# A change to a kernel

A Trainium2 kernel in raw Bass for eight cores. Each change is traced through the code before it is run; then its result is given, and at the end why.

## The inputs

From the reference program:

~~~python
kernel_name = 'mk_macaron_d1_jaxref_1024_391525'
def setup_inputs(seed: int = 0):
    np.random.seed(seed)
    _w = jnp.asarray
    def _L0_attn_setup():
        import jax, jax.numpy as jnp
        import numpy as np
        H = 16
        WIN = 256
        key = jax.random.key(seed)
        k1, k2, k3, k4 = jax.random.split(key, 4)
        B, N, C = (2, 4096, 1024)
        x = jax.random.normal(k1, (B, N, C), dtype=jnp.float32)
        w_qkv = jax.random.normal(k2, (C, 3 * C), dtype=jnp.float32) * 0.02
        w_proj = jax.random.normal(k3, (C, C), dtype=jnp.float32) * 0.02
        b_proj = jax.random.normal(k4, (C,), dtype=jnp.float32) * 0.02
        return {'x': x, 'w_qkv': w_qkv, 'w_proj': w_proj, 'b_proj': b_proj}
    _L0_attn_in = _L0_attn_setup()
    def _L0_ffn_setup():
        import jax, jax.numpy as jnp
        import numpy as np
        B, S, H, E = (4, 2048, 1024, 8)
        key = jax.random.key(seed)
        k1, k2, k3 = jax.random.split(key, 3)
        scale_w = 1.0 / np.sqrt(H)
        return {'x': jax.random.normal(k1, (B, S, H), dtype=jnp.float32), 'router_w': jax.random.normal(k2, (H, E), dtype=jnp.float32) * scale_w, 'router_b': jnp.zeros((E,), dtype=jnp.float32), 'expert_w': jax.random.normal(k3, (E, H, H), dtype=jnp.float32) * scale_w, 'expert_b': jnp.zeros((E, H), dtype=jnp.float32)}
    _L0_ffn_in = _L0_ffn_setup()
    _d = {
        "L0_attn_x": _L0_attn_in["x"],
        "L0_attn_w_qkv": _L0_attn_in["w_qkv"],
        "L0_attn_w_proj": _L0_attn_in["w_proj"],
        "L0_attn_b_proj": _L0_attn_in["b_proj"],
        "L0_ffn_router_w": _L0_ffn_in["router_w"],
        "L0_ffn_router_b": _L0_ffn_in["router_b"],
        "L0_ffn_expert_w": _L0_ffn_in["expert_w"],
        "L0_ffn_expert_b": _L0_ffn_in["expert_b"],
    }
    _x0 = _d["L0_attn_x"]
    _d["L0_attn_x"] = jax.random.normal(jax.random.fold_in(jax.random.key(seed), 1), (32, 2048, 1024), dtype=_x0.dtype)
    del _x0
    return _d
~~~

## The kernel

This version passes the check below. Parts that the changes do not touch are left out, as marked.

~~~python
import numpy as np
import concourse.bass as bass
import concourse.mybir as mybir
from concourse.bass_utils import run_bass_kernel_spmd
F32 = mybir.dt.float32
BF16 = mybir.dt.bfloat16
U32 = mybir.dt.uint32
I32 = mybir.dt.int32
AF = mybir.ActivationFunctionType
ALU = mybir.AluOpType
AX = mybir.AxisListType
B_TOT, S, DM = 32, 2048, 1024
H, DH = 16, 64
NCORE = 8
NSEQ = B_TOT // NCORE
NB = S // 128
NBLK = NSEQ * NB
KC = DM // 128
NE = 8
EPS = 1e-5
NT = NSEQ * S
BAT = 4
NBAT = NBLK // BAT
NPAGE = NBLK + NE - 1
FAR = 1.0e9
LAG = 3
U0, U1 = -20, 4 * NBLK + 15
def chunks_of(b):
    return [c for c in range(3) if 0 <= b % NB + c - 1 < NB]
# ... lines 30 to 38 left out
        for half, at in ((0, LAG + 4), (1, LAG + 5)):
# ... lines 40 to 42 left out
UNITS = fill_units()
UNIT_AT = {(kind, which): i for i, (_, kind, which) in enumerate(UNITS)}
BY_ACT = [0]
BY_DVE = [0]
# ... lines 47 to 49 left out
def units_of(u):
    return [i for i, x in enumerate(UNITS) if x[0] == u]
STEP_UNITS = {u: units_of(u) for u in range(U0, U1)}
class Queue:
    def __init__(self, eng):
        self.e = eng
        self.seen = {}
    def wait_ge(self, sem, n):
        if n > self.seen.get(sem.name, 0):
            self.e.wait_ge(sem, n)
            self.seen[sem.name] = n
    def landed(self, sems, i):
        if i >= 0:
            self.wait_ge(sems[i % len(sems)], 16 * (i // len(sems) + 1))
    def landed_upto(self, sems, n):
        for j in range(len(sems)):
            done = len(range(j, n, len(sems)))
            self.wait_ge(sems[j], 16 * done)
class K:
    pass
def const_layout():
    at, out = 0, {}
    for name, n in (("desc", BAT * NE), ("tri", 72), ("p128", 1), ("evec", NE), ("eps", 1),
                    ("ln2", 1), ("zero", 1)):
        out[name] = (at, at + n)
        at += n
    return out, at
CONST, NCONST = const_layout()
def build_nc():
    nc = bass.Bass("TRN2", target_bir_lowering=False)
    k = K()
    k.x_d = nc.dram_tensor("x", [NT, DM], F32, kind="ExternalInput").ap()
    k.y_d = nc.dram_tensor("y", [NT, DM], F32, kind="ExternalOutput").ap()
    k.wqkv_d = nc.dram_tensor("wqkv", [128, KC, 3 * DM], F32, kind="ExternalInput").ap()
    k.wproj_d = nc.dram_tensor("wproj", [128, KC, DM], F32, kind="ExternalInput").ap()
    k.bproj_d = nc.dram_tensor("bproj", [1, DM], F32, kind="ExternalInput").ap()
    k.rw_d = nc.dram_tensor("rw", [128, KC, NE], F32, kind="ExternalInput").ap()
    k.rb_d = nc.dram_tensor("rb", [1, NE], F32, kind="ExternalInput").ap()
    k.ew_d = nc.dram_tensor("ew", [16, 128, NE, 512], F32, kind="ExternalInput").ap()
    k.eb_d = nc.dram_tensor("eb", [2, NE * 512], F32, kind="ExternalInput").ap()
    k.cf_d = nc.dram_tensor("cf", [128, NCONST], F32, kind="ExternalInput").ap()
    k.cb_d = nc.dram_tensor("cb", [128, 640], BF16, kind="ExternalInput").ap()
    k.xs_d = nc.dram_tensor("xs", [NPAGE * 128, DM], BF16, kind="ExternalOutput").ap()
    k.ys_d = nc.dram_tensor("ys", [NPAGE * 128, DM], BF16, kind="ExternalOutput").ap()
    k.x2_d = nc.dram_tensor("x2", [NT, DM], BF16, kind="ExternalOutput").ap()
    k.tab_d = nc.dram_tensor("tab", [2, 128], U32, kind="ExternalOutput").ap()
    held = []
    def sb(name, shape, dtype):
        t = nc.sbuf_tensor(name, shape, dtype)
        held.append(t)
        return t.__enter__()
    def drop(n):
        while len(held) > n:
            held.pop().__exit__(None, None, None)
    def sem(name):
        s = nc.semaphore(name)
        held.append(s)
        return s.__enter__()
    def sems(name, n):
        return [sem(f"{name}{i}") for i in range(n)]
    k.cf = sb("cf_sb", [128, NCONST], F32)
# ... lines 111 to 114 left out
    k.slot = sb("slot", [128, 2, NBLK], U32)
    k.gate = sb("gate", [128, 2, NBLK], F32)
    k.tabcol = sb("tabcol", [128, 2], U32)
    k.tabrow = sb("tabrow", [1, 2, 128], U32)
# ... lines 119 to 126 left out
    k.b4 = sb("b4", [128, 4], F32)
# ... lines 128 to 146 left out
    k.nmin = sb("nmin", [128, 4, 4], F32)
    k.sums = sb("sums", [128, 4, 4], F32)
    k.rec = sb("rec", [128, 4, 4], F32)
    shared = len(held)
    k.wk = [sb(f"wk{i}", [128, NE * 512], BF16) for i in range(16)]
    k.eb = [sb(f"eb{i}_sb", [128, NE * 512], BF16) for i in range(2)]
    k.xsT = sb("xsT", [128, 3, KC, 128], BF16)
    k.yst = sb("yst", [128, 3, DM], BF16)
    k.xa = sb("xa", [128, 3, DM], F32)
    k.xna = sb("xna", [128, 8, DM], BF16)
    k.xnaT = sb("xnaT", [128, 2, KC, 128], BF16)
    drop(len(held) - 3)
    k.x2c = sb("x2c", [128, 3, DM], BF16)
    k.yg = sb("yg", [128, 3, DM], BF16)
    k.yo = sb("yo", [128, 3, DM], F32)
    drop(shared)
    k.wqk = sb("wqk", [128, KC, 2 * DM], BF16)
    k.wv = sb("wv", [128, KC, DM], BF16)
    k.wp = sb("wp", [128, KC, DM], BF16)
    k.kT = sb("kT", [128, KC, 6 * 128], BF16)
    k.qT = sb("qT", [128, KC, 6 * 128], BF16)
    k.v = sb("vtok", [128, 8, DM], BF16)
    k.xnT = sb("xnT", [128, 2, KC, 256], BF16)
    k.p = sb("p", [128, 4, 4 * 384], BF16)
    k.pT = sb("pT", [128, 4, 12, 128], BF16)
    k.aT = sb("aT", [128, 2, KC, 128], BF16)
    k.x1 = sb("x1", [128, 8, DM], BF16)
    k.ysg = sb("ysg", [128, 2, DM], BF16)
    k.xb = sb("xb", [128, 2, DM], F32)
    k.xn2 = sb("xn2", [128, 2, DM], BF16)
    k.xn3 = sb("xn3", [128, 8, DM], BF16)
    k.xn3T = sb("xn3T", [128, 2, KC, 128], BF16)
    drop(shared)
    ps = nc.psum_tensor("PS", [128, 4096], F32)
    held.append(ps)
    k.ps = ps.__enter__()
    k.s_c = sems("const", 5)
    k.s_eb = sems("expert_bias", 2)
    k.s_wk = sems("expert_w", 16)
# ... lines 186 to 190 left out
    k.s_ys = sems("ys_out", 3)
    k.s_tab = sems("tab", 4)
    k.s_g = sems("ysg_in", 2)
    k.s_xb = sems("xb_in", 2)
    k.s_x2T = sems("xn2_T", 2)
    k.s_x3T = sems("xn3_T", 2)
    k.s_pT = sems("p_T", 4)
    k.s_x2o = sems("x2_out", 4)
    k.s_x2i = sems("x2_in", 3)
    k.s_yg = sems("yg_in", 3)
    k.s_y = sems("y_out", 3)
    k.s_mv = sems("ln_stats", 3)
    k.s_inv = sems("ln_inv", 3)
    k.s_xn = sems("ln_done", 3)
    k.s_lg = sem("logits")
    k.s_ls = sem("logits_shifted")
    k.s_ex = sem("router_exp")
    k.s_oh = sem("one_hot")
    k.s_rk = sem("ranks")
    k.s_rt = sem("slots")
    k.s_te = sem("table")
    k.s_xl = sem("experts_done")
    k.s_bias = sem("bias_added")
    k.s_yc = sem("combined")
    k.s_x1 = sem("x1")
    k.s_xbp = sem("x1_bproj")
    k.s_u = sem("unit")
    k.s_ua = sem("unit_evicted_act")
    k.s_ud = sem("unit_evicted_dve")
    k.s_s = sem("score")
    k.s_m = sem("score_least")
    k.s_e = sem("score_exp")
    k.s_pn = sem("p_normed")
    k.s_pv = sem("pv")
# ... lines 225 to 232 left out
    return nc
def bank(k, i, off=0, width=512):
    return k.ps[:, 512 * i + off:512 * i + off + width]
def cf(k, name, p=128):
    a, b = CONST[name]
    return k.cf[0:p, a:b]
def logit_cols(m):
    return 512 * (m % 2 if m < NBAT else 7)
def rank_cols(m):
    return 512 * (2 + m % 2) if m < NBAT else 512 * 7 + 256
def pages_after(b):
    return min(NPAGE, BAT * (b // BAT + 1) + NE - 1)
def combine_plan():
    plan, done = [[] for _ in range(NPAGE)], 0
    for i in range(NPAGE):
        while done < NBLK and (pages_after(done) + 2 <= i or i == NPAGE - 1):
            plan[i].append(done)
            done += 1
            if i < NPAGE - 1:
                break
    return plan
COMBINE = combine_plan()
class ExpertOffsets:
    def __init__(self, eng):
        self.e = eng
        self.reg = eng.alloc_register("expert")
    def load(self, entry):
        self.e.reg_load(self.reg, entry)
        return self.e.snap(self.reg, min_val=0, max_val=(NE - 1) * 512)
    def give_back(self, v, aps):
        for ap in aps:
            self.e.free_register(bass.RegisterHandle(self.e.lower_ap(ap).regref, self.e.engine))
        self.e.free_register(self.e.lower_val(v * 2))
        self.e.free_register(v.val)
def tensor_program(q, k):
    t = q.e
    def logits(m, b, src):
        j = b % BAT
        if j == 0:
            q.wait_ge(k.s_rt, m - 1 if m < NBAT else m)
        at = logit_cols(m) + NE * j
        for kk in range(KC):
            i = t.matmul(k.ps[:, at:at + NE], src[:, kk, :], k.rw[:, kk, :], start=(kk == 0), stop=(kk == KC - 1))
        i.then_inc(k.s_lg, 1)
    def ranks(m):
        q.wait_ge(k.s_oh, m + 1)
        q.wait_ge(k.s_rt, m - 1)
        at = rank_cols(m)
        oh = k.oh[:, m % 2, :, :]
        tri, ones = k.cb[:, 0:128], k.cb[:, 128:256]
# ... lines 283 to 289 left out
    offsets = ExpertOffsets(t)
    def experts(c):
        q.landed(k.s_tab[2 * c + 1:2 * c + 2], 0)
        v = offsets.load(k.tabrow[0:1, c, 0:1])
        for i in range(NPAGE):
            q.landed(k.s_xsT, c * NPAGE + i)
            if i == 0:
                for j in range(16):
                    q.wait_ge(k.s_wk[j], 16 * (c + 1))
            n = c * NPAGE + i
            q.wait_ge(k.s_bias, 2 * (n - 3) + 2)
            aps = [k.wk[j][:, bass.ds(v, 512)] for j in range(16)]
            ahead = None
            for kk in range(KC):
# ... lines 304 to 306 left out
                if kk == 3 and i + 1 < NPAGE:
                    ahead = offsets.load(k.tabrow[0:1, c, i + 1:i + 2])
            m.then_inc(k.s_xl, 1)
            offsets.give_back(v, aps)
            v = ahead
    def scores(u, pair):
# ... lines 313 to 328 left out
        for at, n, j in runs:
# ... lines 330 to 336 left out
        for sub in range(2):
            at = 512 * (2 * pair + sub) + 128 * side[0]
            out = bass.AP(k.ps, at, [[4096, 128], [256, w // 128], [1, 128]])
            m = t.matmul(out, k.cb[:, 256:384], k.cb[:, a:a + w], start=False, stop=True, skip_group_check=True)
        m.then_inc(k.s_s, 1)
    def unit(i):
        _, kind, which = UNITS[i]
# ... lines 344 to 365 left out
        else:
# ... lines 367 to 369 left out
            for kk in range(KC):
                m = t.matmul(bank(k, out), k.aT[:, b % 2, kk, :], k.wp[:, kk, 512 * half:512 * half + 512],
                             start=(kk == 0), stop=(kk == KC - 1))
        m.then_inc(k.s_u, 1)
    def pv(u):
        b, qd = u // 4, u % 4
# ... lines 376 to 378 left out
        for pair in range(2):
            for j, c in enumerate(ch):
                for sub in range(2):
                    h = 4 * qd + 2 * pair + sub
                    at = 512 * 4 + 256 * (u % 2) + 128 * pair
                    m = t.matmul(k.ps[64 * sub:64 * sub + 64, at:at + 128], k.v[:, (b + c - 1) % 8, 64 * h:64 * h + 64],
                                 k.pT[:, u % 4, (2 * pair + sub) * len(ch) + j, :],
                                 start=(j == 0), stop=(j == len(ch) - 1))
        m.then_inc(k.s_pv, 1)
    for i in range(5):
        q.landed(k.s_c[i:i + 1], 0)
# ... lines 390 to 415 left out
def vector_program(q, k):
    v = q.e
    turn = [0]
    def stats(which, n, src):
        j = turn[0] = 1 - turn[0]
        v.bn_stats(k.mv6[:, j, 0:6], src[:, 0:512])
        v.bn_stats(k.mv6[:, j, 6:12], src[:, 512:1024])
        v.drain()
        q.wait_ge(k.s_inv[which] if which else k.s_xn[0], n - 1)
        v.bn_aggr(k.mva[:, which, n % 2, :], k.mv6[:, j, :]).then_inc(k.s_mv[which], 1)
    def norm(which, n, out, src):
        q.wait_ge(k.s_inv[which], n + 1)
        v.tensor_scalar(out, src, k.mva[:, which, n % 2, 0:1], k.inv[:, which, n % 2, :],
                        op0=ALU.subtract, op1=ALU.mult).then_inc(k.s_xn[which], 1)
    def route_reset():
        for x in (k.cnt, k.lim, k.cur, k.lc, k.nxt, k.te):
            v.memset(x[:, :], 0.0)
        v.drain()
    def bat(ap, n=BAT):
        p, f = ap.ap[0], ap.ap[-1]
        return bass.AP(ap.tensor, ap.offset, [list(p), [0, n], list(f)])
    def per(ap, n=NE):
        p, f = ap.ap[0], ap.ap[-1]
        return bass.AP(ap.tensor, ap.offset, [list(p), list(f), [0, n]])
    def route1(m):
        lg, oh = k.lg[:, m % 2, :, :], k.oh[:, m % 2, :, :]
        desc = cf(k, "desc")
        q.wait_ge(k.s_lg, BAT * (m + 1))
        q.wait_ge(k.s_ex, m - 1)
        at = logit_cols(m)
# ... lines 446 to 448 left out
        v.drain()
        v.tensor_tensor(lg, lg, per(k.b4[:, :]), op=ALU.subtract).then_inc(k.s_ls, 1)
        v.drain()
        v.scalar_tensor_tensor(k.key[:, :, :], lg, 0.0, desc, op0=ALU.is_ge, op1=ALU.mult)
        v.drain()
        v.tensor_reduce(k.b4[:, :], k.key[:, :, :], axis=AX.X, op=ALU.max)
        v.drain()
        v.tensor_tensor(oh, desc, per(k.b4[:, :]), op=ALU.is_equal).then_inc(k.s_oh, 1)
    def route2(m):
        c, j0 = m // NBAT, BAT * (m % NBAT)
        ex, oh = k.ex[:, m % 2, :, :], k.oh[:, m % 2, :, :]
        q.wait_ge(k.s_rk, m + 1)
        at = rank_cols(m)
# ... lines 462 to 471 left out
        v.tensor_tensor(k.pm[:, :, :], bat(k.ni[:, :], NE + 1), cf(k, "tri"), op=ALU.mult)
# ... lines 473 to 479 left out
        v.tensor_scalar(k.e8[:, 1, :], k.nb[:, 0:NE], cf(k, "p128"), None, op0=ALU.is_le)
# ... lines 481 to 483 left out
        v.scalar_tensor_tensor(k.e8[:, 1, :], k.e8[:, 0, :], cf(k, "p128"), k.e8[:, 1, :], op0=ALU.is_gt, op1=ALU.mult)
# ... lines 485 to 492 left out
        v.tensor_tensor(k.lc[:, :], k.lim[:, :], k.cur[:, :], op=ALU.add)
        v.drain()
        v.tensor_reduce(k.sf[:, :], k.s4[:, :, :], axis=AX.X, op=ALU.add)
        q.wait_ge(k.s_ex, m + 1)
        v.tensor_reduce(k.b4[:, :], ex, axis=AX.X, op=ALU.add)
        v.drain()
        v.tensor_copy(k.slot[:, c, j0:j0 + BAT], k.sf[:, :])
        v.reciprocal(k.gate[:, c, j0:j0 + BAT], k.b4[:, :]).then_inc(k.s_rt, 1)
    def table(c):
        v.tensor_tensor(k.te[:, :], k.te[:, :], cf(k, "evec"), op=ALU.mult)
        v.drain()
        v.tensor_reduce(k.tf[:, :], k.te[:, :], axis=AX.X, op=ALU.add)
        v.drain()
        v.tensor_copy(k.tabcol[:, c:c + 1], k.tf[:, :]).then_inc(k.s_te, 1)
    offsets = ExpertOffsets(v)
    def bias(c, i):
        n = c * NPAGE + i
        at = offsets.load(k.tabrow[0:1, c, i:i + 1])
        aps = [k.eb[half][:, bass.ds(at, 512)] for half in range(2)]
        q.wait_ge(k.s_xl, n + 1)
        q.landed(k.s_ys, n - 3)
        for half in range(2):
            v.tensor_tensor(k.yst[:, n % 3, 512 * half:512 * half + 512], bank(k, 2 * (n % 3) + half), aps[half],
                            op=ALU.add).then_inc(k.s_bias, 1)
        offsets.give_back(at, aps)
    def combine(b):
        q.landed(k.s_x2i, b)
        q.landed(k.s_yg, b)
        q.landed(k.s_y, b - 3)
        v.scalar_tensor_tensor(k.yo[:, b % 3, :], k.yg[:, b % 3, :], k.gate[:, 1, b:b + 1], k.x2c[:, b % 3, :],
                               op0=ALU.mult, op1=ALU.add).then_inc(k.s_yc, 1)
    def row_min(u, pair):
        w = 128 * len(chunks_of(u // 4))
        q.wait_ge(k.s_s, 2 * u + pair + 1)
        v.tensor_reduce(k.nmin[:, u % 4, 2 * pair:2 * pair + 2],
                        bass.AP(k.ps, 1024 * pair, [[4096, 128], [512, 2], [1, w]]),
                        axis=AX.X, op=ALU.min).then_inc(k.s_m, 1)
    def recip(u):
        q.wait_ge(k.s_e, 4 * u + 4)
        v.reciprocal(k.rec[:, u % 4, :], k.sums[:, u % 4, :])
        v.drain()
        w = 128 * len(chunks_of(u // 4))
        for h in range(4):
            x = k.p[:, u % 4, w * h:w * (h + 1)]
            m = v.tensor_scalar(x, x, k.rec[:, u % 4, h:h + 1], None, op0=ALU.mult)
        m.then_inc(k.s_pn, 1)
    def first_residual(b):
        q.landed(k.s_g, b)
        q.landed(k.s_xb, b)
        q.landed(k.s_x2o, b - 8)
        v.scalar_tensor_tensor(k.x1[:, b % 8, :], k.ysg[:, b % 2, :], k.gate[:, 0, b:b + 1], k.xb[:, b % 2, :],
                               op0=ALU.mult, op1=ALU.add).then_inc(k.s_x1, 1)
        v.drain()
        stats(1, b, k.x1[:, b % 8, :])
    def second_residual(b, half):
        i = UNIT_AT[("proj", (b, half))]
        q.wait_ge(k.s_u, i + 1)
        q.wait_ge(k.s_xbp, b + 1)
        x = k.x1[:, b % 8, 512 * half:512 * half + 512]
        v.tensor_tensor(x, x, bank(k, 5 + i % 2), op=ALU.add).then_inc(k.s_ud, 1)
    for i in range(5):
        q.landed(k.s_c[i:i + 1], 0)
    route_reset()
    for b in range(NBLK + 3):
        if b < NBLK:
            q.landed(k.s_xa, b)
            stats(0, b, k.xa[:, b % 3, :])
        if b >= 5 and b % 4 == 1:
            route1(b // 4 - 1)
        if b >= 6 and b % 4 == 2:
            route2(b // 4 - 1)
    v.drain()
    table(0)
    q.landed(k.s_eb[0:1], 0)
    q.landed(k.s_eb[1:2], 0)
    q.landed(k.s_tab[1:2], 0)
    for i in range(NPAGE):
        bias(0, i)
    v.drain()
    route_reset()
    for u in range(U0, U1):
# ... lines 574 to 577 left out
        for half, at in ((0, LAG + 5), (1, LAG + 6)):
# ... lines 579 to 598 left out
        if (u - 27) % 16 == 0 and 0 <= (u - 27) // 16 < NBAT:
            route2(NBAT + (u - 27) // 16)
    v.drain()
    table(1)
    q.wait_ge(k.s_eb[0], 32)
    q.wait_ge(k.s_eb[1], 32)
    q.landed(k.s_tab[3:4], 0)
    for i in range(NPAGE):
        bias(1, i)
        for b in COMBINE[i]:
            combine(b)
def scalar_program(q, k):
    a = q.e
    def ln_inv(which, n):
        j = n % 2
        q.wait_ge(k.s_mv[which], n + 1)
        a.activation(k.lnv[:, which, j, :], k.mva[:, which, j, 1:2], AF.Ln, bias=cf(k, "eps"), scale=1.0)
        a.drain()
        q.wait_ge(k.s_xn[which], n - 1)
        a.activation(k.inv[:, which, j, :], k.lnv[:, which, j, :], AF.Exp, bias=cf(k, "zero"),
                     scale=-0.5).then_inc(k.s_inv[which], 1)
    def norm0(b):
        j = b % 2
        a.activation(k.nmi[:, j, 0:1], k.mva[:, 0, j, 0:1], AF.Copy, bias=0.0, scale=-1.0)
        a.drain()
        a.activation(k.nmi[:, j, 1:2], k.nmi[:, j, 0:1], AF.Copy, bias=0.0, scale=k.inv[:, 0, j, :])
        a.drain()
        q.landed(k.s_sc[0], b - 8)
        q.landed(k.s_xaT, b - 8)
        a.activation(k.xna[:, b % 8, :], k.xa[:, b % 3, :], AF.Identity, bias=k.nmi[:, j, 1:2],
                     scale=k.inv[:, 0, j, :]).then_inc(k.s_xn[0], 1)
    def router_exp(m):
        q.wait_ge(k.s_ls, m + 1)
        q.wait_ge(k.s_rt, m - 1)
        a.activation(k.ex[:, m % 2, :, :], k.lg[:, m % 2, :, :], AF.Exp, bias=cf(k, "ln2"), scale=1.0).then_inc(k.s_ex, 1)
    def store_ys(c, i):
        n = c * NPAGE + i
        q.wait_ge(k.s_bias, 2 * n + 2)
        a.dma_start(k.ys_d[128 * i:128 * i + 128, :], k.yst[:, n % 3, :]).then_inc(k.s_ys[n % 3], 16)
    def store_y(b):
        q.wait_ge(k.s_yc, b + 1)
        a.dma_start(k.y_d[128 * b:128 * b + 128, :], k.yo[:, b % 3, :]).then_inc(k.s_y[b % 3], 16)
    def exp(u, h):
        w = 128 * len(chunks_of(u // 4))
        q.wait_ge(k.s_m, 2 * u + h // 2 + 1)
        q.landed(k.s_pT, u - 4)
        a.activation(k.p[:, u % 4, w * h:w * (h + 1)], bank(k, h, 0, w), AF.Exp, bias=k.nmin[:, u % 4, h:h + 1],
                     scale=-1.0, accum_out=k.sums[:, u % 4, h:h + 1]).then_inc(k.s_e, 1)
    def evict(i):
        _, kind, which = UNITS[i]
        if kind == "proj":
            return
        q.wait_ge(k.s_u, i + 1)
        src = bank(k, 5 + i % 2)
        if kind == "v":
            b, half = which
            q.wait_ge(k.s_pv, 4 * (b - 6))
            a.copy(k.v[:, b % 8, 512 * half:512 * half + 512], src).then_inc(k.s_ua, 1)
            return
        g, j = which
        f = 2 * (j // 2)
        at = 256 * (g % 3)
        if j % 2 == 0:
            a.activation(k.qT[:, f:f + 2, at:at + 256], src, AF.Copy, bias=0.0, scale=-0.125).then_inc(k.s_ua, 1)
        else:
            a.copy(k.kT[:, f:f + 2, at:at + 256], src).then_inc(k.s_ua, 1)
    def evict_pv(u):
        b, half = u // 4, u % 4 // 2
        q.wait_ge(k.s_pv, u + 1)
        if b >= 2:
            q.wait_ge(k.s_u, UNIT_AT[("proj", (b - 2, 1))] + 1)
        a.copy(k.aT[:, b % 2, 4 * half:4 * half + 4, :], bank(k, 4)).then_inc(k.s_at, 1)
    for i in range(5):
        q.landed(k.s_c[i:i + 1], 0)
    for b in range(NBLK + 3):
        if b < NBLK:
            ln_inv(0, b)
            norm0(b)
        if b >= 5 and b % 4 == 1:
            router_exp(b // 4 - 1)
    for i in range(NPAGE):
        store_ys(0, i)
    for u in range(U0, U1):
        here = STEP_UNITS[u]
        if 0 <= u < 4 * NBLK:
# ... lines 684 to 694 left out
        for i in here[1:]:
            evict(i)
        if (u - LAG) % 2 == 1 and 0 <= u - LAG < 4 * NBLK:
            evict_pv(u - LAG)
        if (u - 25) % 16 == 0 and 0 <= (u - 25) // 16 < NBAT:
            router_exp(NBAT + (u - 25) // 16)
    for i in range(NPAGE):
        store_ys(1, i)
        for b in COMBINE[i]:
            store_y(b)
def gpsimd_program(q, k):
    p = q.e
    def expert_weights(c, j):
        p.dma_start(k.wk[j][:, :], k.ew_d[j]).then_inc(k.s_wk[j], 16)
    def expert_biases(c):
        for j in range(2):
            p.dma_start(k.eb[j][:, :], k.eb_d[j:j + 1, :].partition_broadcast(128)).then_inc(k.s_eb[j], 16)
    def scatter(c, b, src):
        p.indirect_dma_start(k.xs_d, bass.IndirectOffsetOnAxis(k.slot[:, c, b:b + 1], 0), src,
                             None).then_inc(k.s_sc[c][b % 8], 16)
    def gather(c, b, dst, sems):
        p.indirect_dma_start(dst, None, k.ys_d,
                             bass.IndirectOffsetOnAxis(k.slot[:, c, b:b + 1], 0)).then_inc(sems[b % len(sems)], 16)
    def add_bproj(b):
        q.wait_ge(k.s_xn[1], b + 1)
        x = k.x1[:, b % 8, :]
        p.tensor_tensor(x, x, k.bproj[:, :], op=ALU.add).then_inc(k.s_xbp, 1)
    p.dma_start(k.rw[:, :, :], k.rw_d).then_inc(k.s_c[2], 16)
    p.dma_start(k.bproj[:, :], k.bproj_d[0:1, :].partition_broadcast(128)).then_inc(k.s_c[3], 16)
    expert_weights(0, 0)
    for m in range(NBAT):
        if m + 1 < 16:
            expert_weights(0, m + 1)
        if m == 0:
            expert_biases(0)
        q.wait_ge(k.s_rt, m + 1)
        for b in range(BAT * m, BAT * (m + 1)):
            scatter(0, b, k.xna[:, b % 8, :])
    q.wait_ge(k.s_xl, NPAGE)
    p.dma_start(k.wqk[:, :, 0:DM], k.wqkv_d[:, :, 0:DM]).then_inc(k.s_wb[0], 16)
    p.dma_start(k.wqk[:, :, DM:2 * DM], k.wqkv_d[:, :, DM:2 * DM]).then_inc(k.s_wb[1], 16)
    q.landed_upto(k.s_ys, NPAGE)
    for u in range(U0 - 8, U1):
        if (u + 28) % 4 == 0 and 0 <= (u + 28) // 4 < NBLK:
            b = (u + 28) // 4
            q.wait_ge(k.s_x1, b - 1)
            gather(0, b, k.ysg[:, b % 2, :], k.s_g)
            if b == 1:
                p.dma_start(k.wv[:, :, :], k.wqkv_d[:, :, 2 * DM:3 * DM]).then_inc(k.s_wb[2], 16)
            if b == 2:
                p.dma_start(k.wp[:, :, :], k.wproj_d).then_inc(k.s_wb[3], 16)
        if (u + 18) % 4 == 0 and 0 <= (u + 18) // 4 < NBLK:
            add_bproj((u + 18) // 4)
        if (u - 28) % 16 == 0 and 0 <= (u - 28) // 16 < NBAT:
            m = (u - 28) // 16
            q.wait_ge(k.s_rt, NBAT + m + 1)
            for b in range(BAT * m, BAT * (m + 1)):
                scatter(1, b, k.xn3[:, b % 8, :])
    q.wait_ge(k.s_u, len(UNITS))
    q.wait_ge(k.s_rk, 2 * NBAT)
    q.landed_upto(k.s_sc[1], NBLK)
    q.landed_upto(k.s_x2o, NBLK)
    for j in range(16):
        expert_weights(1, j)
    expert_biases(1)
    for b in range(NBLK):
        q.landed_upto(k.s_ys, NPAGE + pages_after(b))
        q.wait_ge(k.s_yc, b - 2)
        gather(1, b, k.yg[:, b % 3, :], k.s_yg)
def sync_program(q, k):
    y = q.e
    def load_xa(b):
        q.wait_ge(k.s_xn[0], b - 2)
        y.dma_start(k.xa[:, b % 3, :], k.x_d[128 * b:128 * b + 128, :]).then_inc(k.s_xa[b % 3], 16)
    def table(c):
        q.wait_ge(k.s_te, c + 1)
        y.dma_start(k.tab_d[c, :], k.tabcol[:, c:c + 1]).then_inc(k.s_tab[2 * c], 16)
        q.landed(k.s_tab[2 * c:2 * c + 1], 0)
        y.dma_start(k.tabrow[0:1, c, :], k.tab_d[c:c + 1, :]).then_inc(k.s_tab[2 * c + 1], 16)
    def page(c, i):
        n = c * NPAGE + i
        q.wait_ge(k.s_xl, n - 2)
        y.dma_start_transpose(k.xsT[:, n % 3, :, :], k.xs_d[128 * i:128 * i + 128, :]).then_inc(k.s_xsT[n % 3], 16)
    def load_xb(b):
        q.wait_ge(k.s_x1, b - 1)
        y.dma_start(k.xb[:, b % 2, :], k.x_d[128 * b:128 * b + 128, :]).then_inc(k.s_xb[b % 2], 16)
    def turn_xn2(b):
        g = b // 2
        q.wait_ge(k.s_xn[1], b + 1)
        if g >= 2:
            q.wait_ge(k.s_u, UNIT_AT[("qk", (g - 2, 7))] + 1)
        y.dma_start_transpose(k.xnT[:, g % 2, :, 128 * (b % 2):128 * (b % 2) + 128],
                              k.xn2[:, b % 2, :]).then_inc(k.s_x2T[b % 2], 16)
    def turn_xn3(b):
        q.wait_ge(k.s_xn[2], b + 1)
        q.wait_ge(k.s_lg, NBLK + b - 1)
        y.dma_start_transpose(k.xn3T[:, b % 2, :, :], k.xn3[:, b % 8, :]).then_inc(k.s_x3T[b % 2], 16)
    def turn_p(u):
        n = len(chunks_of(u // 4))
        q.wait_ge(k.s_pn, u + 1)
        q.wait_ge(k.s_pv, u - 3)
        y.dma_start_transpose(k.pT[:, u % 4, 0:4 * n, :], k.p[:, u % 4, 0:512 * n]).then_inc(k.s_pT[u % 4], 16)
    def store_x2(b):
        q.wait_ge(k.s_ud, 2 * b + 2)
        y.dma_start(k.x2_d[128 * b:128 * b + 128, :], k.x1[:, b % 8, :]).then_inc(k.s_x2o[b % 4], 16)
    y.dma_start(k.cf[:, :], k.cf_d).then_inc(k.s_c[0], 16)
    y.dma_start(k.cb[:, :], k.cb_d).then_inc(k.s_c[1], 16)
    y.dma_start(k.rb[:, :], k.rb_d[0:1, :].partition_broadcast(128)).then_inc(k.s_c[4], 16)
    load_xa(0)
    load_xa(1)
    for b in range(NBLK):
        if b + 2 < NBLK:
# ... lines 807 to 810 left out
    table(0)
    q.landed_upto(k.s_sc[0], NBLK)
    for i in range(NPAGE):
        page(0, i)
    q.wait_ge(k.s_xl, NPAGE)
    q.landed_upto(k.s_ys, NPAGE)
    for u in range(U0 - 8, U1):
        if (u + 28) % 4 == 0 and 0 <= (u + 28) // 4 < NBLK:
            load_xb((u + 28) // 4)
        if (u + 18) % 4 == 0 and 0 <= (u + 18) // 4 < NBLK:
            turn_xn2((u + 18) // 4)
        if (u - 10) % 4 == 0 and 0 <= (u - 10) // 4 < NBLK:
            store_x2((u - 10) // 4)
        if 0 <= u - 1 < 4 * NBLK:
# ... lines 825 to 827 left out
    table(1)
    q.landed_upto(k.s_sc[1], NBLK)
    q.landed_upto(k.s_x2o, NBLK)
    q.wait_ge(k.s_u, len(UNITS))
    q.wait_ge(k.s_rk, 2 * NBAT)
    def load_x2(b):
        if b < NBLK:
            q.wait_ge(k.s_yc, b - 2)
            y.dma_start(k.x2c[:, b % 3, :], k.x2_d[128 * b:128 * b + 128, :]).then_inc(k.s_x2i[b % 3], 16)
    for b in range(3):
        load_x2(b)
    for i in range(NPAGE + 3):
        if i < NPAGE:
            page(1, i)
        if 3 <= i:
            for b in COMBINE[i - 3]:
                load_x2(b + 3)
    q.landed_upto(k.s_y, NBLK)
def _pm_kf(w):
    f = w.shape[1]
    return np.ascontiguousarray(w.reshape(KC, 128, f).transpose(1, 0, 2))
def _pm_ew(w):
    return np.ascontiguousarray(
        w.reshape(NE, KC, 128, 2, 512).transpose(1, 3, 2, 0, 4).reshape(16, 128, NE, 512))
def _consts():
    import ml_dtypes
    r = np.arange(128)
    cfa = np.zeros((128, NCONST), np.float32)
    def put(name, x):
        a, b = CONST[name]
        cfa[:, a:b] = x
    put("desc", np.tile(np.arange(NE, 0, -1), BAT)[None, :])
    tri = np.ones((NE + 1, NE))
    tri[:NE] = np.arange(NE)[:, None] > np.arange(NE)[None, :]
    put("tri", tri.reshape(1, -1))
    put("p128", 128.0 * r[:, None])
    put("evec", 512.0 * np.arange(NE)[None, :])
    put("eps", EPS)
    put("ln2", np.log(2.0))
    cba = np.ones((128, 640), np.float32)
    cba[:, 0:128] = r[:, None] < r[None, :]
    cba[:, 256:384] = np.eye(128)
    cba[:, 384:512] = np.where(r[:, None] <= r[None, :], 0.0, FAR)
    cba[:, 512:640] = np.where(r[:, None] >= r[None, :], 0.0, FAR)
    return cfa, cba.astype(ml_dtypes.bfloat16)
def kernel(L0_attn_x, L0_attn_w_qkv, L0_attn_w_proj, L0_attn_b_proj,
           L0_ffn_router_w, L0_ffn_router_b, L0_ffn_expert_w, L0_ffn_expert_b):
    x = np.asarray(L0_attn_x, dtype=np.float32)
    cfa, cba = _consts()
    eb = np.asarray(L0_ffn_expert_b, dtype=np.float32).reshape(NE, 2, 512)
    w = {
# ... lines 879 to 884 left out
        "eb": np.ascontiguousarray(eb.transpose(1, 0, 2)).reshape(2, NE * 512),
        "cf": cfa, "cb": cba,
    }
    nc = build_nc()
    in_maps = [{"x": np.ascontiguousarray(x[NSEQ * c:NSEQ * (c + 1)].reshape(-1, DM)), **w}
               for c in range(NCORE)]
    res = run_bass_kernel_spmd(nc, in_maps, core_ids=list(range(NCORE)))
    out = np.concatenate([np.asarray(r["y"]).reshape(NSEQ, S, DM) for r in res.results], axis=0)
    return out.astype(np.float32)
~~~

## The check

Each version is built for the chip and then run in the instruction-level simulator with its race detector on. The run must end, and the outputs must be finite and agree with the reference within bounds. A version can fail by a data race, a semaphore race, a deadlock, NaN or inf, wrong values, a read of memory that it has not written, or a refusal by the build. The simulator fills memory that was never written with NaN and refuses most reads of bytes that still belong to an earlier tile.

## Change 1, to the kernel above

~~~diff
--- before.py
+++ after.py
@@ -69,7 +69,7 @@
     pass
 def const_layout():
     at, out = 0, {}
-    for name, n in (("desc", BAT * NE), ("tri", 72), ("p128", 1), ("evec", NE), ("eps", 1),
+    for name, n in (("desc", BAT * NE), ("tri", 72), ("p128", 1), ("evec", NE), ("eps", 1), ("none", 1), ("tok", 2 * NBLK),
                     ("ln2", 1), ("zero", 1)):
         out[name] = (at, at + n)
         at += n
@@ -79,7 +79,7 @@
     nc = bass.Bass("TRN2", target_bir_lowering=False)
     k = K()
     k.x_d = nc.dram_tensor("x", [NT, DM], F32, kind="ExternalInput").ap()
-    k.y_d = nc.dram_tensor("y", [NT, DM], F32, kind="ExternalOutput").ap()
+    k.y_d = nc.dram_tensor("y", [NT + 128, DM], F32, kind="ExternalOutput").ap()
     k.wqkv_d = nc.dram_tensor("wqkv", [128, KC, 3 * DM], F32, kind="ExternalInput").ap()
     k.wproj_d = nc.dram_tensor("wproj", [128, KC, DM], F32, kind="ExternalInput").ap()
     k.bproj_d = nc.dram_tensor("bproj", [1, DM], F32, kind="ExternalInput").ap()
@@ -91,7 +91,10 @@
     k.cb_d = nc.dram_tensor("cb", [128, 640], BF16, kind="ExternalInput").ap()
     k.xs_d = nc.dram_tensor("xs", [NPAGE * 128, DM], BF16, kind="ExternalOutput").ap()
     k.ys_d = nc.dram_tensor("ys", [NPAGE * 128, DM], BF16, kind="ExternalOutput").ap()
-    k.x2_d = nc.dram_tensor("x2", [NT, DM], BF16, kind="ExternalOutput").ap()
+    k.x2_d = nc.dram_tensor("x2", [NT + 128, DM], BF16, kind="ExternalOutput").ap()
+    k.meta_d = nc.dram_tensor("meta", [NPAGE * 128, 2], F32, kind="ExternalOutput").ap()
+    k.wkc_d = nc.dram_tensor("wkc", [16, 128, NE * 512], BF16, kind="ExternalOutput").ap()
+    k.ebc_d = nc.dram_tensor("ebc", [2, 128, NE * 512], BF16, kind="ExternalOutput").ap()
     k.tab_d = nc.dram_tensor("tab", [2, 128], U32, kind="ExternalOutput").ap()
     held = []
     def sb(name, shape, dtype):
@@ -147,6 +150,8 @@
     k.nmin = sb("nmin", [128, 4, 4], F32)
     k.sums = sb("sums", [128, 4, 4], F32)
     k.rec = sb("rec", [128, 4, 4], F32)
+    k.meta = sb("meta_sb", [128, NBLK, 2], F32)
+    k.mz = sb("meta_zero", [128, 2 * NPAGE], F32)
     shared = len(held)
     k.wk = [sb(f"wk{i}", [128, NE * 512], BF16) for i in range(16)]
     k.eb = [sb(f"eb{i}_sb", [128, NE * 512], BF16) for i in range(2)]
@@ -155,25 +160,28 @@
     k.xa = sb("xa", [128, 3, DM], F32)
     k.xna = sb("xna", [128, 8, DM], BF16)
     k.xnaT = sb("xnaT", [128, 2, KC, 128], BF16)
-    drop(len(held) - 3)
-    k.x2c = sb("x2c", [128, 3, DM], BF16)
-    k.yg = sb("yg", [128, 3, DM], BF16)
+    drop(len(held) - 4)
+    k.x2g = sb("x2g", [128, 4, DM], BF16)
+    k.z = sb("z", [128, 3, DM], F32)
     k.yo = sb("yo", [128, 3, DM], F32)
+    k.mt = sb("mt", [128, NPAGE, 2], F32)
+    k.me = sb("me", [128, NPAGE], F32)
+    k.ix = sb("ix", [128, NPAGE], U32)
     drop(shared)
     k.wqk = sb("wqk", [128, KC, 2 * DM], BF16)
     k.wv = sb("wv", [128, KC, DM], BF16)
+    k.xnT = sb("xnT", [128, 2, KC, 256], BF16)
     k.wp = sb("wp", [128, KC, DM], BF16)
     k.kT = sb("kT", [128, KC, 6 * 128], BF16)
     k.qT = sb("qT", [128, KC, 6 * 128], BF16)
     k.v = sb("vtok", [128, 8, DM], BF16)
-    k.xnT = sb("xnT", [128, 2, KC, 256], BF16)
     k.p = sb("p", [128, 4, 4 * 384], BF16)
     k.pT = sb("pT", [128, 4, 12, 128], BF16)
     k.aT = sb("aT", [128, 2, KC, 128], BF16)
+    k.xn2 = sb("xn2", [128, 2, DM], BF16)
     k.x1 = sb("x1", [128, 8, DM], BF16)
     k.ysg = sb("ysg", [128, 2, DM], BF16)
     k.xb = sb("xb", [128, 2, DM], F32)
-    k.xn2 = sb("xn2", [128, 2, DM], BF16)
     k.xn3 = sb("xn3", [128, 8, DM], BF16)
     k.xn3T = sb("xn3T", [128, 2, KC, 128], BF16)
     drop(shared)
@@ -196,8 +204,14 @@
     k.s_x3T = sems("xn3_T", 2)
     k.s_pT = sems("p_T", 4)
     k.s_x2o = sems("x2_out", 4)
-    k.s_x2i = sems("x2_in", 3)
-    k.s_yg = sems("yg_in", 3)
+    k.s_mz = sem("meta_zero")
+    k.s_mzo = sem("meta_cleared")
+    k.s_ms = sems("meta_out", 8)
+    k.s_mt = sems("meta_in", 3)
+    k.s_wc = sems("expert_copy", 18)
+    k.s_x2g = sems("x2_gathered", 4)
+    k.s_ix = sem("page_tokens")
+    k.s_z = sem("x2_with_bias")
     k.s_y = sems("y_out", 3)
     k.s_mv = sems("ln_stats", 3)
     k.s_inv = sems("ln_inv", 3)
@@ -211,7 +225,6 @@
     k.s_te = sem("table")
     k.s_xl = sem("experts_done")
     k.s_bias = sem("bias_added")
-    k.s_yc = sem("combined")
     k.s_x1 = sem("x1")
     k.s_xbp = sem("x1_bproj")
     k.s_u = sem("unit")
@@ -240,18 +253,7 @@
     return 512 * (m % 2 if m < NBAT else 7)
 def rank_cols(m):
     return 512 * (2 + m % 2) if m < NBAT else 512 * 7 + 256
-def pages_after(b):
-    return min(NPAGE, BAT * (b // BAT + 1) + NE - 1)
-def combine_plan():
-    plan, done = [[] for _ in range(NPAGE)], 0
-    for i in range(NPAGE):
-        while done < NBLK and (pages_after(done) + 2 <= i or i == NPAGE - 1):
-            plan[i].append(done)
-            done += 1
-            if i < NPAGE - 1:
-                break
-    return plan
-COMBINE = combine_plan()
+GROUPS = [(0, 8), (8, 40), (40, NPAGE)]
 class ExpertOffsets:
     def __init__(self, eng):
         self.e = eng
@@ -497,7 +499,8 @@
         v.tensor_reduce(k.b4[:, :], ex, axis=AX.X, op=ALU.add)
         v.drain()
         v.tensor_copy(k.slot[:, c, j0:j0 + BAT], k.sf[:, :])
-        v.reciprocal(k.gate[:, c, j0:j0 + BAT], k.b4[:, :]).then_inc(k.s_rt, 1)
+        gate = k.gate[:, 0, j0:j0 + BAT] if c == 0 else k.meta[:, j0:j0 + BAT, 1]
+        v.reciprocal(gate, k.b4[:, :]).then_inc(k.s_rt, 1)
     def table(c):
         v.tensor_tensor(k.te[:, :], k.te[:, :], cf(k, "evec"), op=ALU.mult)
         v.drain()
@@ -505,9 +508,9 @@
         v.drain()
         v.tensor_copy(k.tabcol[:, c:c + 1], k.tf[:, :]).then_inc(k.s_te, 1)
     offsets = ExpertOffsets(v)
-    def bias(c, i):
-        n = c * NPAGE + i
-        at = offsets.load(k.tabrow[0:1, c, i:i + 1])
+    def bias(i):
+        n = i
+        at = offsets.load(k.tabrow[0:1, 0, i:i + 1])
         aps = [k.eb[half][:, bass.ds(at, 512)] for half in range(2)]
         q.wait_ge(k.s_xl, n + 1)
         q.landed(k.s_ys, n - 3)
@@ -515,12 +518,31 @@
             v.tensor_tensor(k.yst[:, n % 3, 512 * half:512 * half + 512], bank(k, 2 * (n % 3) + half), aps[half],
                             op=ALU.add).then_inc(k.s_bias, 1)
         offsets.give_back(at, aps)
-    def combine(b):
-        q.landed(k.s_x2i, b)
-        q.landed(k.s_yg, b)
-        q.landed(k.s_y, b - 3)
-        v.scalar_tensor_tensor(k.yo[:, b % 3, :], k.yg[:, b % 3, :], k.gate[:, 1, b:b + 1], k.x2c[:, b % 3, :],
-                               op0=ALU.mult, op1=ALU.add).then_inc(k.s_yc, 1)
+    def tokens(g):
+        a, b = GROUPS[g]
+        q.landed(k.s_mt[g:g + 1], 0)
+        v.tensor_scalar(k.me[:, a:b], k.mt[:, a:b, 0], 0.5, cf(k, "none"), op0=ALU.is_le, op1=ALU.mult)
+        v.drain()
+        v.scalar_tensor_tensor(k.ix[:, a:b], k.mt[:, a:b, 0], -1.0, k.me[:, a:b], op0=ALU.add,
+                               op1=ALU.add).then_inc(k.s_ix, 1)
+    def gated_bias(i):
+        at = offsets.load(k.tabrow[0:1, 1, i:i + 1])
+        aps = [k.eb[half][:, bass.ds(at, 512)] for half in range(2)]
+        q.landed(k.s_x2g, i)
+        for half in range(2):
+            h = slice(512 * half, 512 * half + 512)
+            m = v.scalar_tensor_tensor(k.z[:, i % 3, h], aps[half], k.mt[:, i, 1:2], k.x2g[:, i % 4, h],
+                                       op0=ALU.mult, op1=ALU.add)
+        m.then_inc(k.s_z, 1)
+        offsets.give_back(at, aps)
+    def finish(i):
+        n = NPAGE + i
+        q.wait_ge(k.s_xl, n + 1)
+        q.landed(k.s_y, i - 3)
+        for half in range(2):
+            h = slice(512 * half, 512 * half + 512)
+            v.scalar_tensor_tensor(k.yo[:, i % 3, h], bank(k, 2 * (n % 3) + half), k.mt[:, i, 1:2], k.z[:, i % 3, h],
+                                   op0=ALU.mult, op1=ALU.add).then_inc(k.s_bias, 1)
     def row_min(u, pair):
         w = 128 * len(chunks_of(u // 4))
         q.wait_ge(k.s_s, 2 * u + pair + 1)
@@ -552,6 +574,8 @@
         v.tensor_tensor(x, x, bank(k, 5 + i % 2), op=ALU.add).then_inc(k.s_ud, 1)
     for i in range(5):
         q.landed(k.s_c[i:i + 1], 0)
+    v.memset(k.mz[:, :], 0.0).then_inc(k.s_mz, 1)
+    v.tensor_copy(k.meta[:, :, :], cf(k, "tok"))
     route_reset()
     for b in range(NBLK + 3):
         if b < NBLK:
@@ -567,7 +591,7 @@
     q.landed(k.s_eb[1:2], 0)
     q.landed(k.s_tab[1:2], 0)
     for i in range(NPAGE):
-        bias(0, i)
+        bias(i)
     v.drain()
     route_reset()
     for u in range(U0, U1):
@@ -603,10 +627,15 @@
     q.wait_ge(k.s_eb[0], 32)
     q.wait_ge(k.s_eb[1], 32)
     q.landed(k.s_tab[3:4], 0)
+    tokens(0)
+    gated_bias(0)
     for i in range(NPAGE):
-        bias(1, i)
-        for b in COMBINE[i]:
-            combine(b)
+        if i == 2:
+            tokens(1)
+            tokens(2)
+        if i + 1 < NPAGE:
+            gated_bias(i + 1)
+        finish(i)
 def scalar_program(q, k):
     a = q.e
     def ln_inv(which, n):
@@ -631,13 +660,10 @@
         q.wait_ge(k.s_ls, m + 1)
         q.wait_ge(k.s_rt, m - 1)
         a.activation(k.ex[:, m % 2, :, :], k.lg[:, m % 2, :, :], AF.Exp, bias=cf(k, "ln2"), scale=1.0).then_inc(k.s_ex, 1)
-    def store_ys(c, i):
-        n = c * NPAGE + i
+    def store_ys(i):
+        n = i
         q.wait_ge(k.s_bias, 2 * n + 2)
         a.dma_start(k.ys_d[128 * i:128 * i + 128, :], k.yst[:, n % 3, :]).then_inc(k.s_ys[n % 3], 16)
-    def store_y(b):
-        q.wait_ge(k.s_yc, b + 1)
-        a.dma_start(k.y_d[128 * b:128 * b + 128, :], k.yo[:, b % 3, :]).then_inc(k.s_y[b % 3], 16)
     def exp(u, h):
         w = 128 * len(chunks_of(u // 4))
         q.wait_ge(k.s_m, 2 * u + h // 2 + 1)
@@ -677,7 +703,7 @@
         if b >= 5 and b % 4 == 1:
             router_exp(b // 4 - 1)
     for i in range(NPAGE):
-        store_ys(0, i)
+        store_ys(i)
     for u in range(U0, U1):
         here = STEP_UNITS[u]
         if 0 <= u < 4 * NBLK:
@@ -698,39 +724,52 @@
             evict_pv(u - LAG)
         if (u - 25) % 16 == 0 and 0 <= (u - 25) // 16 < NBAT:
             router_exp(NBAT + (u - 25) // 16)
-    for i in range(NPAGE):
-        store_ys(1, i)
-        for b in COMBINE[i]:
-            store_y(b)
 def gpsimd_program(q, k):
     p = q.e
-    def expert_weights(c, j):
+    def expert_weights(j):
         p.dma_start(k.wk[j][:, :], k.ew_d[j]).then_inc(k.s_wk[j], 16)
-    def expert_biases(c):
+    def expert_biases():
         for j in range(2):
             p.dma_start(k.eb[j][:, :], k.eb_d[j:j + 1, :].partition_broadcast(128)).then_inc(k.s_eb[j], 16)
+    def weights_again(js):
+        for j in js:
+            p.dma_start(k.wk[j][:, :], k.wkc_d[j]).then_inc(k.s_wk[j], 16)
     def scatter(c, b, src):
         p.indirect_dma_start(k.xs_d, bass.IndirectOffsetOnAxis(k.slot[:, c, b:b + 1], 0), src,
                              None).then_inc(k.s_sc[c][b % 8], 16)
-    def gather(c, b, dst, sems):
-        p.indirect_dma_start(dst, None, k.ys_d,
-                             bass.IndirectOffsetOnAxis(k.slot[:, c, b:b + 1], 0)).then_inc(sems[b % len(sems)], 16)
+    def gather_ys(b):
+        p.indirect_dma_start(k.ysg[:, b % 2, :], None, k.ys_d,
+                             bass.IndirectOffsetOnAxis(k.slot[:, 0, b:b + 1], 0)).then_inc(k.s_g[b % 2], 16)
+    def scatter_meta(b):
+        p.indirect_dma_start(k.meta_d, bass.IndirectOffsetOnAxis(k.slot[:, 1, b:b + 1], 0), k.meta[:, b, :],
+                             None).then_inc(k.s_ms[b % 8], 16)
+    def gather_x2(i):
+        q.wait_ge(k.s_ix, 1 + sum(a <= i for a, _ in GROUPS[1:]))
+        q.wait_ge(k.s_z, i - 3)
+        p.indirect_dma_start(k.x2g[:, i % 4, :], None, k.x2_d,
+                             bass.IndirectOffsetOnAxis(k.ix[:, i:i + 1], 0)).then_inc(k.s_x2g[i % 4], 16)
+    def scatter_y(i):
+        q.wait_ge(k.s_bias, 2 * (NPAGE + i) + 2)
+        p.indirect_dma_start(k.y_d, bass.IndirectOffsetOnAxis(k.ix[:, i:i + 1], 0), k.yo[:, i % 3, :],
+                             None).then_inc(k.s_y[i % 3], 16)
     def add_bproj(b):
         q.wait_ge(k.s_xn[1], b + 1)
         x = k.x1[:, b % 8, :]
         p.tensor_tensor(x, x, k.bproj[:, :], op=ALU.add).then_inc(k.s_xbp, 1)
     p.dma_start(k.rw[:, :, :], k.rw_d).then_inc(k.s_c[2], 16)
     p.dma_start(k.bproj[:, :], k.bproj_d[0:1, :].partition_broadcast(128)).then_inc(k.s_c[3], 16)
-    expert_weights(0, 0)
+    expert_weights(0)
     for m in range(NBAT):
         if m + 1 < 16:
-            expert_weights(0, m + 1)
+            expert_weights(m + 1)
         if m == 0:
-            expert_biases(0)
+            expert_biases()
         q.wait_ge(k.s_rt, m + 1)
         for b in range(BAT * m, BAT * (m + 1)):
             scatter(0, b, k.xna[:, b % 8, :])
     q.wait_ge(k.s_xl, NPAGE)
+    for j in range(18):
+        q.landed(k.s_wc[j:j + 1], 0)
     p.dma_start(k.wqk[:, :, 0:DM], k.wqkv_d[:, :, 0:DM]).then_inc(k.s_wb[0], 16)
     p.dma_start(k.wqk[:, :, DM:2 * DM], k.wqkv_d[:, :, DM:2 * DM]).then_inc(k.s_wb[1], 16)
     q.landed_upto(k.s_ys, NPAGE)
@@ -738,29 +777,43 @@
         if (u + 28) % 4 == 0 and 0 <= (u + 28) // 4 < NBLK:
             b = (u + 28) // 4
             q.wait_ge(k.s_x1, b - 1)
-            gather(0, b, k.ysg[:, b % 2, :], k.s_g)
+            gather_ys(b)
             if b == 1:
                 p.dma_start(k.wv[:, :, :], k.wqkv_d[:, :, 2 * DM:3 * DM]).then_inc(k.s_wb[2], 16)
             if b == 2:
                 p.dma_start(k.wp[:, :, :], k.wproj_d).then_inc(k.s_wb[3], 16)
         if (u + 18) % 4 == 0 and 0 <= (u + 18) // 4 < NBLK:
             add_bproj((u + 18) // 4)
+        if u == 4 * NBLK - 12:
+            q.wait_ge(k.s_u, UNIT_AT[("qk", (NBLK // 2 - 1, 7))] + 1)
+            weights_again(range(0, 7))
+        if u == 4 * NBLK + 1:
+            q.wait_ge(k.s_s, 8 * NBLK)
+            weights_again((9, 10, 11))
+        if u == 4 * NBLK + 4:
+            q.wait_ge(k.s_pv, 4 * NBLK)
+            weights_again((12, 13, 14, 15))
+            p.dma_start(k.eb[0][:, :], k.ebc_d[0]).then_inc(k.s_eb[0], 16)
+        if u == 4 * NBLK + 6:
+            q.wait_ge(k.s_u, len(UNITS))
+            weights_again((7, 8))
+            p.dma_start(k.eb[1][:, :], k.ebc_d[1]).then_inc(k.s_eb[1], 16)
         if (u - 28) % 16 == 0 and 0 <= (u - 28) // 16 < NBAT:
             m = (u - 28) // 16
             q.wait_ge(k.s_rt, NBAT + m + 1)
             for b in range(BAT * m, BAT * (m + 1)):
                 scatter(1, b, k.xn3[:, b % 8, :])
-    q.wait_ge(k.s_u, len(UNITS))
+                q.wait_ge(k.s_mzo, 16)
+                q.landed(k.s_ms, b - 8)
+                scatter_meta(b)
     q.wait_ge(k.s_rk, 2 * NBAT)
     q.landed_upto(k.s_sc[1], NBLK)
     q.landed_upto(k.s_x2o, NBLK)
-    for j in range(16):
-        expert_weights(1, j)
-    expert_biases(1)
-    for b in range(NBLK):
-        q.landed_upto(k.s_ys, NPAGE + pages_after(b))
-        q.wait_ge(k.s_yc, b - 2)
-        gather(1, b, k.yg[:, b % 3, :], k.s_yg)
+    for i in range(NPAGE + 3):
+        if i < NPAGE:
+            gather_x2(i)
+        if i >= 3:
+            scatter_y(i - 3)
 def sync_program(q, k):
     y = q.e
     def load_xa(b):
@@ -800,6 +853,8 @@
     y.dma_start(k.cf[:, :], k.cf_d).then_inc(k.s_c[0], 16)
     y.dma_start(k.cb[:, :], k.cb_d).then_inc(k.s_c[1], 16)
     y.dma_start(k.rb[:, :], k.rb_d[0:1, :].partition_broadcast(128)).then_inc(k.s_c[4], 16)
+    q.wait_ge(k.s_mz, 1)
+    y.dma_start(k.meta_d.rearrange("(p a) c -> p (a c)", p=128), k.mz[:, :]).then_inc(k.s_mzo, 16)
     load_xa(0)
     load_xa(1)
     for b in range(NBLK):
@@ -812,8 +867,16 @@
     q.landed_upto(k.s_sc[0], NBLK)
     for i in range(NPAGE):
         page(0, i)
+        if i < 16:
+            q.wait_ge(k.s_wk[i], 16)
+            y.dma_start(k.wkc_d[i], k.wk[i][:, :]).then_inc(k.s_wc[i], 16)
+        elif i < 18:
+            q.wait_ge(k.s_eb[i - 16], 16)
+            y.dma_start(k.ebc_d[i - 16], k.eb[i - 16][:, :]).then_inc(k.s_wc[i], 16)
     q.wait_ge(k.s_xl, NPAGE)
     q.landed_upto(k.s_ys, NPAGE)
+    for j in range(18):
+        q.landed(k.s_wc[j:j + 1], 0)
     for u in range(U0 - 8, U1):
         if (u + 28) % 4 == 0 and 0 <= (u + 28) // 4 < NBLK:
             load_xb((u + 28) // 4)
@@ -830,19 +893,13 @@
     q.landed_upto(k.s_x2o, NBLK)
     q.wait_ge(k.s_u, len(UNITS))
     q.wait_ge(k.s_rk, 2 * NBAT)
-    def load_x2(b):
-        if b < NBLK:
-            q.wait_ge(k.s_yc, b - 2)
-            y.dma_start(k.x2c[:, b % 3, :], k.x2_d[128 * b:128 * b + 128, :]).then_inc(k.s_x2i[b % 3], 16)
-    for b in range(3):
-        load_x2(b)
-    for i in range(NPAGE + 3):
-        if i < NPAGE:
-            page(1, i)
-        if 3 <= i:
-            for b in COMBINE[i - 3]:
-                load_x2(b + 3)
-    q.landed_upto(k.s_y, NBLK)
+    q.landed_upto(k.s_ms, NBLK)
+    for g, (a, b) in enumerate(GROUPS):
+        y.dma_start(k.mt[:, a:b, :],
+                    k.meta_d[128 * a:128 * b, :].rearrange("(n p) c -> p n c", p=128)).then_inc(k.s_mt[g], 16)
+    for i in range(NPAGE):
+        page(1, i)
+    q.landed_upto(k.s_y, NPAGE)
 def _pm_kf(w):
     f = w.shape[1]
     return np.ascontiguousarray(w.reshape(KC, 128, f).transpose(1, 0, 2))
@@ -863,6 +920,10 @@
     put("p128", 128.0 * r[:, None])
     put("evec", 512.0 * np.arange(NE)[None, :])
     put("eps", EPS)
+    put("none", NT + 1 + r[:, None])
+    tok = np.zeros((128, NBLK, 2))
+    tok[:, :, 0] = r[:, None] + 128 * np.arange(NBLK)[None, :] + 1
+    put("tok", tok.reshape(128, -1))
     put("ln2", np.log(2.0))
     cba = np.ones((128, 640), np.float32)
     cba[:, 0:128] = r[:, None] < r[None, :]
@@ -889,5 +950,5 @@
     in_maps = [{"x": np.ascontiguousarray(x[NSEQ * c:NSEQ * (c + 1)].reshape(-1, DM)), **w}
                for c in range(NCORE)]
     res = run_bass_kernel_spmd(nc, in_maps, core_ids=list(range(NCORE)))
-    out = np.concatenate([np.asarray(r["y"]).reshape(NSEQ, S, DM) for r in res.results], axis=0)
+    out = np.concatenate([np.asarray(r["y"])[:NT].reshape(NSEQ, S, DM) for r in res.results], axis=0)
     return out.astype(np.float32)
~~~

### Trace

1. Hunks in order.
- Constants `none` and `tok` are added.
- `y_d` and `x2_d` gain 128 rows. DRAM `meta`, `wkc` and `ebc` are new.
- SBUF `k.meta` and `k.mz` are new. The overlay after `drop(len(held) - 4)` holds x2g, z, yo, mt, me, ix.
- `xnT` and `xn2` move within the attention overlay.
- Semaphores mz, mzo, ms, mt, wc, x2g, ix, z replace x2i, yg, yc.
- COMBINE becomes GROUPS. The second-pass gate goes to `k.meta[..., 1]`.
- Vector: `bias(1, i)`/`combine` become `tokens`, `gated_bias`, `finish`. Scalar loses its second-pass stores.
- Pool reloads bf16 weights early, scatters meta, gathers x2 rows and scatters y rows. Sync clears meta, copies weights out and loads mt.

2. Sizes. NBLK=64, NBAT=16, NPAGE=71, NT=8192. Offsets in KiB from `shared`:
- wk0..15 at 0-128, eb0 128-136, eb1 136-144, xsT 144-150. Popping four (xnaT, xna, xa, yst) puts x2g at 150-158, z 158-170, yo 170-182, then mt, me, ix up to about 183.1.
- Attention: wqk 0-32, wv 32-48, xnT 48-56, wp 56-72, kT 72-84, qT 84-96, v 96-112, p 112-124, pT 124-136, aT 136-140, xn2 140-144, x1 144-160, ysg 160-164, xb 164-172, xn3 172-188, xn3T 188-192.
- Growth outside the overlay is about 1.6 KiB. Part of the shared allocation is left out, so no total is formed.

3. Do the early reloads overwrite live bytes?
- wk0-6 (0-56: wqk, wv, xnT) follow `UNIT_AT[("qk", (NBLK // 2 - 1, 7))] + 1`. Whether the last v units precede that unit lies in left-out `fill_units`. `turn_xn2` reuses xnT on the same kind of wait, which is consistent with it.
- wk9-11 (72-96) are exactly kT and qT, after `s_s` 512 = 64·4·2 scores.
- wk12-15 and eb0 (96-136) are v, p, pT, after `s_pv` 256.
- wk7-8 are wp; eb1 is aT and xn2; both wait for all units.
The printed waits match the bytes.

4. Do the weight copies race with phase-two loads? Sync waits `s_wk[i]` 16, then stores to `wkc_d` on `s_wc`. Pool waits on all 18 `s_wc` before loading wqk. Vector and scalar writes into the overlay follow Pool's later loads or gathers. The second increment (32) comes after sync's wait at 16 has passed. Closed.

5. Meta. Vector copies `tok` (128 columns) to [128,64,2]; `cf(k, "tri")` is likewise used flat against a 3-D tile. The gate column is written before `s_rt`, and Pool waits `NBAT + m + 1`. The clear is waited by `q.wait_ge(k.s_mzo, 16)`. `landed(k.s_ms, b - 8)` keeps one scatter per semaphore. Sync loads mt after all of `s_ms`. Closed.

6. Indices. A real row gives mt0 = token+1, me = 0, ix = token. A pad gives 0 - 1 + 8193 + r = 8192 + r, inside 8320 rows. The conversion writes uint32 from exact fp32 integers. The x2_d rows from 8192 on are never written, yet are gathered. The passing pages likewise read unwritten xs_d pad rows (71·128 - 8192 = 896 of them), so DRAM output tensors are evidently readable; the results land past row NT, which `[:NT]` drops.

7. Does the new loop hang? Vector: tokens(0), gated_bias(0), then per i gated_bias(i+1), finish(i). Pool: gather_x2(i), scatter_y(i-3). gather_x2(i) needs z(i-4). finish(i) needs scatter_y(i-3), issued in Pool trip i, which needs finish(i-3). At i=8 the gather needs `s_ix` 2, given by tokens(1) at vector trip 2. At the end Pool runs to trip 73 for scatter_y(70). No cycle.

8. Overlay writes of the last phase. x2g over x1: Pool waits `s_x2o`. z over x1, ysg, xb: vector waits for x2g, which follows those waits. yo, mt and ix over xn3: `s_sc[1]` has landed and `s_rk` covers the transposes. PSUM: finish gives two `s_bias` increments per page, as the old bias did. Closed.

9. Vector neighbours. gated_bias(i) writes `k.z[:, i % 3, h]`; finish(i) reads that z as its tensor input. Which line completes the write before the read?
- Trip 0 stream: z(0) two halves, z(1) two halves, wait `s_xl` 72, finish(0) reading z(0). No `v.drain()` stands between.
- `s_z` is incremented by vector, but only Pool waits on it.
- Does a wait reach it indirectly? finish(i) waits `s_xl` from PE, which does not depend on z. The `s_y` wait for i-3 goes back to gather_x2(i), which needs only z(i-4). gated_bias(i+1) waits x2g(i+1), whose gather needs `s_z` i-2, so z(i-3). None covers z(i).
- Middle trip i=30: the newest z known complete through semaphores is z(27), and finish(30) reads z(30). Last trip i=70: no gated_bias(71); only finish(69) stands between.

10. How strong is that? On the VectorE page the Trainium skill says that the implicit pipeline drain does not make a same-engine read-after-write safe; a semaphore does, and on silicon one intervening op removed the stale read. So the chip might give right numbers, but nothing formally orders the pair. The printed code places an explicit drain before such reads elsewhere: `recip` after reciprocal, `first_residual` before stats, and `tokens` itself between me and ix. The removed `combine` took inputs only from DMAs and older gates. At page 0 this pair has neither drain nor wait.

11. Second place: y_d pad rows. scatter_y(i), (i+1) and (i+2) can be in flight together, since finish(i) waits only for scatter i-3. Page pads on partition r all go to row 8192+r. The 896 pad rows fall in few pages, so neighbouring pages can write one row. On the DMA page the Trainium skill says that two DMAs through the same engine are not ordered, so these are unordered DRAM writes too. Values there are discarded. Whether data-dependent rows are compared is not shown.

12. Weighing. Layout, counts and indices hold. The z read-after-write is present at `finish(0)`, whatever the data, and is met first; the pad-row writes come later and depend on routing. The forecast is a data race on z between gated_bias and finish, with some room for a checker that accepts in-order vector instructions with others between.

Verdict before the run: it fails with a data race (chance of passing: 33 in 100).

### Result

The version failed with a data race.

~~~text
RaceCondition: Single-core race (core 0)
READ(z) without proper synchronization with prior op WRITE(z) which is DVE instruction #3877, but this READ is only synchronized with DVE instructions through #3876.
Prior Instruction I-30397 : DVE TensorScalarPtr out=[dt.float32@z_set:[[3072, 128], [1, 512]]] in=[dt.bfloat16@eb0_sb_set:R[DVE_tmp_30400][[4096, 128], [1, 512]], dt.float32@mt_set+1:[[142, 128], [1, 1]], dt.bfloat16@x2g_set:[[4096, 128], [1, 512]]] op0=AluOpType.mult reverse0=False op1=AluOpType.add reverse1=False apply_transpose=False is_tensor_scalar_addr=False is_scalar_tensor_tensor=True is_tensor_tensor_scan=False negate_second_output=False 
Current Instruction I-30418 : DVE TensorScalarPtr out=[dt.float32@yo_set:[[3072, 128], [1, 512]]] in=[dt.float32@PS_set+2048:[[4096, 128], [1, 512]], dt.float32@mt_set+1:[[142, 128], [1, 1]], dt.float32@z_set:[[3072, 128], [1, 512]]] op0=AluOpType.mult reverse0=False op1=AluOpType.add reverse1=False apply_transpose=False is_tensor_scalar_addr=False is_scalar_tensor_tensor=True is_tensor_tensor_scan=False negate_second_output=False  update:S[bias_added]++1
~~~

## Trying a fix

Step 9 found it: WRITE(z) #3877 is `gated_bias(0)`, the READ is `finish(0)`, synchronized only through #3876. A drain before `finish` reads z must complete those writes, and also covers z reuse. Step 11's overlapping y pad-row scatters need completion waits too.

~~~diff
--- before.py
+++ after.py
@@ -540,4 +540,5 @@
         q.wait_ge(k.s_xl, n + 1)
         q.landed(k.s_y, i - 3)
+        v.drain()
         for half in range(2):
             h = slice(512 * half, 512 * half + 512)
@@ -751,4 +752,5 @@
     def scatter_y(i):
         q.wait_ge(k.s_bias, 2 * (NPAGE + i) + 2)
+        q.landed(k.s_y, i - 1)
         p.indirect_dma_start(k.y_d, bass.IndirectOffsetOnAxis(k.ix[:, i:i + 1], 0), k.yo[:, i % 3, :],
                              None).then_inc(k.s_y[i % 3], 16)
~~~

Each `finish(i)` now drains both halves of z(i) before reading them, and the drain in `finish(i - 1)` completes the read of z(i-2) before `gated_bias(i + 1)` reuses its slot. Each y scatter waits for the preceding one, so repeated pad rows are ordered. That wait needs only an issued DMA, so it adds no cycle. A later fault, perhaps in gathering unwritten x2 rows, remains the main risk. Chance of passing: 82 in 100.

The patched version passed the check.

The pass confirms that the reported z pair is ordered; the patched version was not run on a chip. "A drain before `finish` reads z must complete those writes" is too strong: for those writes a wait on `s_z` for i + 1 would also do, without holding `finish(i)` for `gated_bias(i + 1)`. That wait alone would not cover the slot's reuse, since it does not reach the read by `finish(i - 2)` before `gated_bias(i + 1)` writes there; the drain does. The scatter wait was not tested alone, so the run does not prove it needed; it gives up the overlap of up to three y scatters, pages without pads included.

## Why change 1 failed

The deciding rule is the detector's: a reader must be synchronized with the writing instruction, and program order on DVE does not count. The Trainium skill's VectorE page agrees that the implicit DRAIN does not make a same-engine read-after-write safe. Before the change `combine` needed no drain of its own: `yg` and `x2c` came by DMA behind `landed` waits, and the gates were written before the `v.drain()` ahead of `table(1)`.

Harm on a chip is unclear: the same page measured that one intervening DVE op removes the stale read, and here three stand between at page 0.

The trace in hindsight. Step 9 decided it, down to the reported pair at page 0. One number there is wrong: "the newest z known complete through semaphores is z(27)". The `s_y` wait of `finish(30)` follows scatter 27, hence `finish(27)`, which stands behind `gated_bias(28)`; counted by prefix as the message does, z(28) is covered, still short of z(30). The step's claim that `s_xl` from PE "does not depend on z" holds only for the first three pages: from page 3 on `experts` waits `q.wait_ge(k.s_bias, 2 * (n - 3) + 2)`, which leads back to `finish(i-3)` as well.

Step 3 rested on left-out `fill_units`, and step 6 on an inference about unwritten DRAM, which the pass of the patched version agrees with.

Step 11's overlap is real in the printed code, though whether pads meet depends on routing. The runs do not settle whether the check would report it, since the patched version keeps scatters apart with `q.landed(k.s_y, i - 1)`.

To carry over. When a fused step is split so that one Vector instruction fills an SBUF buffer which a later Vector instruction reads, look between them for a drain or a wait that leads back to the writer or to a Vector instruction behind it. Waits that trace back only to Vector instructions before the writer do not cover it.
